# A change to a kernel

A Trainium2 kernel in Tile for eight cores. Each change is traced through the code before it is run; then its result is given, and at the end why.

## The kernel

This version passes the check below. Lines that stand in the diff are not repeated here, as marked.

~~~python
import numpy as np
import ml_dtypes
import concourse.bass as bass
from concourse import mybir
BF = mybir.dt.bfloat16
F32 = mybir.dt.float32
ALU = mybir.AluOpType
ACTF = mybir.ActivationFunctionType
AX = mybir.AxisListType
D = 128
H = 16
HD = 8
# ... lines 13 to 19 stand in the diff
KEEP = 50
ISQ = 1.0 / float(np.sqrt(8.0))
GROUPS = [(24, 0, 0, 1), (40, 24, 0, 1), (64, 0, 1, 2)]
def input_shard_spec():
    return {
        "x": (("core_a", "core_b"), None, None),
        "ctx_1024": (("core_a", "core_b"), None, None),
    }
def _const_tables():
    a = np.zeros((8, 128, 384), np.float32)
    b = np.zeros((8, 128, 256 + 128 + 128 + 256 + 128 + 256), np.float32)
    t = np.arange(128)[:, None]
    j = np.arange(128)[None, :]
    for pid in range(8):
        par = pid % 2
        r = np.arange(64)
        tok = 2 * r + par
        strict = ((j < t) & (j > 0)).astype(np.float32)
        sel = (t == tok[None, :]).astype(np.float32)
        lneg = -(t < tok[None, :]).astype(np.float32)
        a[pid] = np.concatenate([np.eye(128), strict, sel, lneg], 1)
        first = np.ones((128, 128)) * (j > 0)
        smask1 = np.concatenate([first, (j < t).astype(np.float32)], 1)
        cz = (j > tok[:, None])
        def rows(m):
            o = np.zeros((128, m.shape[1]), np.float32)
            o[: m.shape[0]] = m
            return o
        pen0 = rows(cz[:24] * MASKED)
        pen1 = rows(cz[24:] * FAR)
        penb = rows(np.concatenate([np.zeros((64, 128)), cz * FAR], 1))
        eye = (j == tok[:, None])
        ney1 = rows((1 - eye[24:]) * MASKED)
        neyb = rows(np.concatenate([np.ones((64, 128)), 1 - eye], 1) * MASKED)
        b[pid] = np.concatenate([smask1, pen0, pen1, penb, ney1, neyb], 1)
    return a.astype(ml_dtypes.bfloat16), b.astype(ml_dtypes.bfloat16)
def kernel(tc, ins, outs):
    nc = tc.nc
    V, S, G, T, SP = nc.vector, nc.scalar, nc.gpsimd, nc.tensor, nc.sync
    out = outs[0]
    ta, tb = _const_tables()
    dca = nc.inline_tensor(ta, name="cst_a")
    dcb = nc.inline_tensor(tb, name="cst_b")
    from contextlib import ExitStack
# ... lines 64 to 80 stand in the diff
    S.dma_start(out=wa[:], in_=ins["L0_attn_w_attn"].rearrange("(c p) i -> p c i", p=128))
    pid = SP.partition_id()
    ca = cp.tile([128, 384], BF, name="ca")
# ... lines 84 to 89 stand in the diff
    S.dma_start(out=ctxr[:], in_=ins["ctx_1024"][0, 1536:1601, :])
# ... lines 91 to 131 stand in the diff
    w3 = cp.tile([128, 10, 64], BF, name="w3")
    w2 = cp.tile([128, 5, D], BF, name="w2")
    SP.dma_start(out=w1[:, 0:8, :], in_=ins["L0_ffn_routed_w1"].rearrange("e d h -> d e h"))
    SP.dma_start(out=w1[:, 8:10, :], in_=ins["L0_ffn_shared_w1"].rearrange("e d h -> d e h"))
    SP.dma_start(out=w3[:, 0:8, :], in_=ins["L0_ffn_routed_w3"].rearrange("e d h -> d e h"))
# ... lines 137 to 244 stand in the diff
        else:
            T.matmul(pf[:n, 0:128], lhsT=lneg[:, 0:n], rhs=s1[:, 0:128], start=True, stop=False)
# ... lines 247 to 304 stand in the diff
                    T.matmul(o, lhsT=s0[:], rhs=lr, start=False, stop=False)
                else:
# ... lines 307 to 429 stand in the diff
        cc.remote_dma_broadcast_einops(every[:], mine[:], remote_sem=recv, repeat="R p g f -> S p g R f")
        cc.wait_inc(recv, 16, acquire=[every[:]])
    ov = out[:, :, :].rearrange("b (r two) d -> r b (two d)", two=2)
    engs = [SP, S, SP]
    for gi, r0 in ((0, 0), (1, 24), (2, 64)):
        n = GROUPS[gi][0]
        engs[gi].dma_start(out=ov[r0:r0 + n], in_=every[:n, gi, :, :].rearrange("p (b two) d -> p b (two d)", two=2))
    es.close()
~~~

## The check

Each version is built for the chip and then run in the instruction-level simulator with its race detector on. The run must end, and the outputs must be finite and agree with the reference within bounds. A version can fail by a data race, a semaphore race, a deadlock, NaN or inf, wrong values, a read of memory that it has not written, or a refusal by the build. The simulator fills memory that was never written with NaN and refuses most reads of bytes that still belong to an earlier tile. Tile gives a tile its slot at its first write; tiles of one tag take their slots in the order in which the code first writes them, while other ready work may be reordered; a deadlock over slots is found when the kernel is built.

## Change 1, to the kernel above

~~~diff
--- before.py
+++ after.py
@@ -13,7 +13,7 @@
 NCTX = 1601
 NKT = 13
 EPS = 1e-5
-MASKED = -32768.0
+MASKED = -1.0e30
 FAR = -3.3e38
 TAKEN = -3.0e38
 PADV = -2.0e38
@@ -64,17 +64,32 @@
     es = ExitStack()
     cp = es.enter_context(tc.sbuf_pool(name="cp", bufs=1))
     wk = es.enter_context(tc.sbuf_pool(name="wk", bufs=2))
-    pp = es.enter_context(tc.sbuf_pool(name="pp", bufs=1))
     pb = es.enter_context(tc.sbuf_pool(name="pb", bufs=4))
     psc = es.enter_context(tc.psum_pool(name="psc", bufs=2))
     pso = es.enter_context(tc.psum_pool(name="pso", bufs=1))
-    psm = es.enter_context(tc.psum_pool(name="psm", bufs=3))
+    psx = es.enter_context(tc.psum_pool(name="psx", bufs=1))
+    pss = es.enter_context(tc.psum_pool(name="pss", bufs=2))
+    pools = {"c": (psc, 2), "o": (pso, 1), "x": (psx, 1), "s": (pss, 1)}
     def bc(ap, shape):
         return ap.to_broadcast(shape)
-    def misc(shape, dt=F32):
-        n = 512 if dt == F32 else 1024
-        t = psm.tile([128, n], dt, name="misc", tag="misc")
-        return t
+    def ps(tag, dt=F32):
+        pool, banks = pools[tag]
+        return pool.tile([128, banks * (512 if dt == F32 else 1024)], dt, name=f"ps_{tag}", tag=f"ps_{tag}")
+    hmask = cp.tile([128, H], F32, name="hmask")
+    G.memset(hmask[:], ISQ)
+    G.affine_select(out=hmask[:], in_=hmask[:], pattern=[[-HD, H]], compare_op=ALU.is_ge, fill=0.0, base=0, channel_multiplier=1)
+    G.affine_select(out=hmask[:], in_=hmask[:], pattern=[[HD, H]], compare_op=ALU.is_ge, fill=0.0, base=HD - 1, channel_multiplier=-1)
+    mhalf = cp.tile([128, 2], F32, name="mhalf")
+    G.memset(mhalf[:], -0.5)
+    brow = cp.tile([128, 7, D], BF, name="brow")
+    V.memset(brow[:], 0.0)
+    rrow = cp.tile([128, 8], BF, name="rrow")
+    V.memset(rrow[:], 0.0)
+    ones = cp.tile([128, 64], BF, name="ones")
+    V.memset(ones[:], 1.0)
+    negone = cp.tile([128, 64], BF, name="negone")
+    V.memset(negone[:], -1.0)
+    S.preload_act_table_set("exp_and_others")
     x_sb = cp.tile([128, 2, D], BF, name="x_sb")
     SP.dma_start(out=x_sb[:], in_=ins["x"][0].rearrange("(t p) d -> p t d", p=128))
     wa = cp.tile([128, 3, D], BF, name="wa")
@@ -84,6 +99,7 @@
     SP.dma_start(out=ca[:], in_=dca[bass.ds(pid, 1), :, :].rearrange("o p f -> (o p) f"))
     ident, smask0 = ca[:, 0:128], ca[:, 128:256]
     sel, lneg = ca[:, 256:320], ca[:, 320:384]
+    S.dma_start(out=brow[0:1, 0:3, :], in_=ins["L0_attn_b_attn"].rearrange("(o c d) -> o c d", o=1, c=3))
     ctxm = cp.tile([128, 12, D], BF, name="ctxm")
     SP.dma_start(out=ctxm[:], in_=ins["ctx_1024"][0, 0:1536, :].rearrange("(p k) d -> p k d", k=12))
     ctxr = cp.tile([65, D], BF, name="ctxr")
@@ -91,41 +107,37 @@
     wx = cp.tile([128, 5, D], BF, name="wx")
     SP.dma_start(out=wx[:, 0, :], in_=ins["L0_xattn_Wk"][:, :])
     SP.dma_start(out=wx[:, 1, :], in_=ins["L0_xattn_Wv"][:, :])
-    S.dma_start(out=wx[:, 2, :], in_=ins["L0_attn_w_proj"][:, :])
     cb = cp.tile([128, 1152], BF, name="cb")
     SP.dma_start(out=cb[:], in_=dcb[bass.ds(pid, 1), :, :].rearrange("o p f -> (o p) f"))
     smask1, pen0, pen1 = cb[:, 0:256], cb[:, 256:384], cb[:, 384:512]
     penb, ney1, neyb = cb[:, 512:768], cb[:, 768:896], cb[:, 896:1152]
+    SP.dma_start(out=wx[:, 2, :], in_=ins["L0_attn_w_proj"][:, :])
     SP.dma_start(out=wx[:, 3, :], in_=ins["L0_xattn_Wq"][:, :])
     SP.dma_start(out=wx[:, 4, :], in_=ins["L0_xattn_Wo"][:, :])
-    bcol = cp.tile([128, 6], BF, name="bcol")
-    ba = ins["L0_attn_b_attn"].rearrange("(c p) -> p c", p=128)
-    G.dma_start(out=bcol[:, 0:3], in_=ba)
-    for k, nm in enumerate(("L0_xattn_bq", "L0_xattn_bk", "L0_xattn_bv")):
-        G.dma_start(out=bcol[:, 3 + k:4 + k], in_=ins[nm].rearrange("(p o) -> p o", o=1))
-    brow = cp.tile([128, 2, D], BF, name="brow")
-    G.memset(brow[:], 0.0)
-    ones = cp.tile([128, 64], BF, name="ones")
-    G.memset(ones[:], 1.0)
-    negone = cp.tile([128, 64], BF, name="negone")
-    G.memset(negone[:], -1.0)
-    rrow = cp.tile([128, 8], BF, name="rrow")
-    G.memset(rrow[:], 0.0)
-    G.dma_start(out=brow[0:1, 0, :], in_=ins["L0_attn_b_proj"].rearrange("(o d) -> o d", o=1))
-    G.dma_start(out=brow[0:1, 1, :], in_=ins["L0_xattn_bo"].rearrange("(o d) -> o d", o=1))
+    for k, nm in ((3, "L0_xattn_bq"), (4, "L0_xattn_bk"), (5, "L0_xattn_bv"), (6, "L0_xattn_bo")):
+        G.dma_start(out=brow[0:1, k, :], in_=ins[nm].rearrange("(o d) -> o d", o=1))
+    prow = cp.tile([128, D], BF, name="prow")
+    G.memset(prow[:], 0.0)
+    G.dma_start(out=prow[0:1, :], in_=ins["L0_attn_b_proj"].rearrange("(o d) -> o d", o=1))
     G.dma_start(out=rrow[0:1, :], in_=ins["L0_ffn_router_b"].rearrange("(o d) -> o d", o=1))
-    hmask = cp.tile([128, H], F32, name="hmask")
-    G.memset(hmask[:], ISQ)
-    G.affine_select(out=hmask[:], in_=hmask[:], pattern=[[-HD, H]], compare_op=ALU.is_ge, fill=0.0, base=0, channel_multiplier=1)
-    G.affine_select(out=hmask[:], in_=hmask[:], pattern=[[HD, H]], compare_op=ALU.is_ge, fill=0.0, base=HD - 1, channel_multiplier=-1)
+    va = cp.tile([128, 2, 8, 17], BF, name="va")
+    G.memset(va[:, :, :, 16:17], 1.0)
+    vc = cp.tile([128, NKT, 8, 17], BF, name="vc")
+    G.memset(vc[:, :, :, 16:17], 1.0)
+    work, mk = {}, {}
+    for gi in (1, 2):
+        w = GROUPS[gi][3] * 128
+        work[gi] = cp.tile([128, w + 8], F32, name=f"work{gi}")
+        G.memset(work[gi][:, w:w + 8], PADV)
+        mk[gi] = cp.tile([128, w], BF, name=f"mk{gi}")
+        G.memset(mk[gi][:], 0.0)
+    mk[0] = pen0
     hm = {}
     for r in (4, 2):
         t = cp.tile([128, H // r, r], F32, name=f"hmx{r}")
         G.tensor_copy(t[:], hmask[:].rearrange("p (a r) -> p a r", r=r))
         o = cp.tile([128, r], F32, name=f"hm{r}")
-        V.tensor_reduce(o[:], t[:].rearrange("p a r -> p r a"), AX.X, ALU.max)
-        V.tensor_scalar(o[:], o[:], 0.0, None, ALU.is_gt)
-        hm[r] = o
+        hm[r] = (t, o)
     rw = cp.tile([128, 8], BF, name="rw")
     G.dma_start(out=rw[:], in_=ins["L0_ffn_router_w"][:, :])
     w1 = cp.tile([128, 10, 64], BF, name="w1")
@@ -137,108 +149,130 @@
     SP.dma_start(out=w3[:, 8:10, :], in_=ins["L0_ffn_shared_w3"].rearrange("e d h -> d e h"))
     SP.dma_start(out=w2[:, 0:4, :], in_=ins["L0_ffn_routed_w2"].rearrange("e h d -> (e h) d").rearrange("(a q) d -> q a d", q=128))
     SP.dma_start(out=w2[:, 4, :], in_=ins["L0_ffn_shared_w2"].rearrange("e h d -> (e h) d"))
-    def layernorm(src, n, t, name):
-        st = wk.tile([128, 6], F32, name="ln_st", tag="ln_st")
-        V.bn_stats(st[:n], src)
-        mv = wk.tile([128, 2], F32, name="ln_mv", tag="ln_mv")
-        V.bn_aggr(mv[:n], st[:n])
-        rs = wk.tile([128, 1], F32, name="ln_rs", tag="ln_rs")
-        S.activation(rs[:n], mv[:n, 1:2], ACTF.Ln, bias=epsc[:n], scale=1.0)
-        S.activation(rs[:n], rs[:n], ACTF.Exp, scale=-0.5)
+    identf = cp.tile([128, 64], F32, name="identf")
+    G.tensor_copy(identf[:], ident[:, 0:64])
+    def ln_stats(srcs, n):
+        k = len(srcs)
+        st = wk.tile([128, k, 6], F32, name="ln_st", tag="ln_st")
+        mv = wk.tile([128, k, 2], F32, name="ln_mv", tag="ln_mv")
+        for t, s in enumerate(srcs):
+            V.bn_stats(st[:n, t, :], s)
+            V.bn_aggr(mv[:n, t, :], st[:n, t, :])
+        rs = wk.tile([128, k], F32, name="ln_rs", tag="ln_rs")
+        G.tensor_scalar(rs[:n], mv[:n, :, 1], EPS, None, ALU.add)
+        G.tensor_tensor(rs[:n], rs[:n], mhalf[:n, 0:k], ALU.pow)
+        return mv, rs
+    def layernorm(src, n, name):
+        mv, rs = ln_stats([src], n)
         xn = wk.tile([128, D], BF, name=name, tag="xn")
-        V.tensor_scalar(xn[:n], src, mv[:n, 0:1], rs[:n], ALU.subtract, ALU.mult)
+        V.tensor_scalar(xn[:n], src, mv[:n, 0, 0:1], rs[:n, 0:1], ALU.subtract, ALU.mult)
         return xn
-    epsc = cp.tile([128, 1], F32, name="epsc")
-    V.memset(epsc[:], EPS)
-    S.preload_act_table_set("natural_log_exp_and_others")
-    xn1 = [layernorm(x_sb[:, t, :], 128, t, f"xn1_{t}") for t in range(2)]
-    pt = misc([128, 384], BF)
+    mv, rs = ln_stats([x_sb[:, 0, :], x_sb[:, 1, :]], 128)
+    xn1 = cp.tile([128, 2, D], BF, name="xn1")
+    for t in range(2):
+        V.tensor_scalar(xn1[:, t, :], x_sb[:, t, :], mv[:, t, 0:1], rs[:, t:t + 1], ALU.subtract, ALU.mult)
+    pt = ps("c", BF)
     for c in range(3):
         T.transpose(pt[:, c * 128:(c + 1) * 128], wa[:, c, :], ident)
     waT = cp.tile([128, 3, D], BF, name="waT")
     S.copy(waT[:].rearrange("p a b -> p (a b)"), pt[:, 0:384])
-    pt = misc([128, 256], BF)
+    bcf = cp.tile([128, 6], F32, name="bcf")
+    pbc = ps("s")
+    for c in range(3):
+        T.matmul(pbc[:, c:c + 1], lhsT=brow[:, c, :], rhs=ones[:, 0:1], start=True, stop=True)
+    S.copy(bcf[:, 0:3], pbc[:, 0:3])
+    pt = ps("x", BF)
     for t in range(2):
-        T.transpose(pt[:, t * 128:(t + 1) * 128], xn1[t][:], ident)
+        T.transpose(pt[:, t * 128:(t + 1) * 128], xn1[:, t, :], ident)
     xnT = cp.tile([128, 256], BF, name="xnT")
     V.tensor_copy(xnT[:], pt[:, 0:256])
-    po = misc([128, 128])
+    po = ps("s")
     for t in range(2):
-        T.matmul(po[:, t * 64:(t + 1) * 64], lhsT=xn1[t][:], rhs=sel, start=True, stop=True)
+        T.matmul(po[:, t * 64:(t + 1) * 64], lhsT=xn1[:, t, :], rhs=sel, start=True, stop=True)
     xnTo = cp.tile([128, 128], BF, name="xnTo")
     S.copy(xnTo[:], po[:, 0:128])
-    pq = misc([128, 256])
-    T.matmul(pq[:, 0:256], lhsT=waT[:, 0, :], rhs=xnT[:], start=True, stop=True)
-    pk = misc([128, 256])
-    T.matmul(pk[:, 0:256], lhsT=waT[:, 1, :], rhs=xnT[:], start=True, stop=True)
-    bcf = cp.tile([128, 6], F32, name="bcf")
-    V.tensor_copy(bcf[:], bcol[:])
+    pqk = ps("o")
+    T.matmul(pqk[:, 0:256], lhsT=waT[:, 1, :], rhs=xnT[:], start=True, stop=True)
+    T.matmul(pqk[:, 256:512], lhsT=waT[:, 0, :], rhs=xnT[:], start=True, stop=True)
+    pqo = ps("c")
+    T.matmul(pqo[:, 0:128], lhsT=waT[:, 0, :], rhs=xnTo[:], start=True, stop=True)
+    kT = cp.tile([128, 256], BF, name="kT")
+    S.activation(kT[:], pqk[:, 0:256], ACTF.Identity, bias=bcf[:, 1:2], scale=1.0)
     q0T = cp.tile([128, 256], BF, name="q0T")
-    V.tensor_scalar(q0T[:], pq[:, 0:256], bcf[:, 0:1], hmask[:, 0:1], ALU.add, ALU.mult)
-    kT = cp.tile([128, 256], BF, name="kT")
-    S.activation(kT[:], pk[:, 0:256], ACTF.Identity, bias=bcf[:, 1:2], scale=1.0)
-    pqo = misc([128, 128])
-    T.matmul(pqo[:, 0:128], lhsT=waT[:, 0, :], rhs=xnTo[:], start=True, stop=True)
-    ps = misc([128, 384])
-    T.matmul(ps[:, 0:128], lhsT=q0T[:, 0:128], rhs=kT[:, 0:128], start=True, stop=True)
-    T.matmul(ps[:, 128:384], lhsT=q0T[:, 128:256], rhs=kT[:], start=True, stop=True)
-    s0 = cp.tile([128, 128], BF, name="s0")
-    V.scalar_tensor_tensor(s0[:], ps[:, 0:128], 0.0, smask0, ALU.max, ALU.mult)
-    def build_bd(src_ps, bias, n, name):
-        bd = wk.tile([128, H, n], BF, name=name)
-        V.scalar_tensor_tensor(
+    V.tensor_scalar(q0T[:], pqk[:, 256:512], bcf[:, 0:1], hmask[:, 0:1], ALU.add, ALU.mult)
+    def build_bd(eng, src_ps, bias, n, name):
+        bd = cp.tile([128, H, n], BF, name=name)
+        if eng is G:
+            G.tensor_tensor(bd[:], bc(src_ps.unsqueeze(1), [128, H, n]), bc(hmask[:].unsqueeze(2), [128, H, n]), ALU.mult)
+            return bd
+        eng.scalar_tensor_tensor(
             bd[:], bc(src_ps.unsqueeze(1), [128, H, n]), bias,
             bc(hmask[:].unsqueeze(2), [128, H, n]), ALU.add, ALU.mult)
         return bd
     bds = [None] * 3
-    bds[0] = build_bd(pqo[:, 0:24], bcf[:, 0:1], 24, "bd0")
-    pv = misc([128, 256])
+    bds[0] = build_bd(V, pqo[:, 0:24], bcf[:, 0:1], 24, "bd0")
+    psr = ps("s")
+    T.matmul(psr[:, 0:128], lhsT=q0T[:, 0:128], rhs=kT[:, 0:128], start=True, stop=True)
+    T.matmul(psr[:, 128:384], lhsT=q0T[:, 128:256], rhs=kT[:], start=True, stop=True)
+    s0 = cp.tile([128, 128], BF, name="s0")
+    V.scalar_tensor_tensor(s0[:], psr[:, 0:128], 0.0, smask0, ALU.max, ALU.mult)
+    pv = ps("x")
     for t in range(2):
         T.matmul(pv[:, t * 128:(t + 1) * 128], lhsT=xnT[:, t * 128:(t + 1) * 128], rhs=waT[:, 2, :], start=True, stop=True)
-    va = cp.tile([128, 2, 8, 17], BF, name="va")
-    G.memset(va[:], 1.0)
     S.copy(va[:, :, :, 0:16], pv[:, 0:256].rearrange("p (t a b) -> p t a b", t=2, a=8))
-    bds[1] = build_bd(pqo[:, 24:64], bcf[:, 0:1], 40, "bd1")
     s1 = cp.tile([128, 256], BF, name="s1")
-    V.scalar_tensor_tensor(s1[:], ps[:, 128:384], 0.0, smask1, ALU.max, ALU.mult)
-    bds[2] = build_bd(pqo[:, 64:128], bcf[:, 0:1], 64, "bd2")
-    pt = misc([128, 640], BF)
+    V.scalar_tensor_tensor(s1[:], psr[:, 128:384], 0.0, smask1, ALU.max, ALU.mult)
+    for r in (4, 2):
+        t, o = hm[r]
+        V.tensor_reduce(o[:], t[:].rearrange("p a r -> p r a"), AX.X, ALU.max)
+        V.tensor_scalar(o[:], o[:], 0.0, None, ALU.is_gt)
+    qoT = cp.tile([128, 104], F32, name="qoT")
+    V.tensor_scalar(qoT[:], pqo[:, 24:128], bcf[:, 0:1], None, ALU.add)
+    bds[1] = build_bd(G, qoT[:, 0:40], bcf[:, 0:1], 40, "bd1")
+    bds[2] = build_bd(G, qoT[:, 40:104], bcf[:, 0:1], 64, "bd2")
+    wxT = cp.tile([128, 5, D], BF, name="wxT")
+    pt = ps("o", BF)
     for c in range(5):
         T.transpose(pt[:, c * 128:(c + 1) * 128], wx[:, c, :], ident)
-    wxT = cp.tile([128, 5, D], BF, name="wxT")
     S.copy(wxT[:].rearrange("p a b -> p (a b)"), pt[:, 0:640])
+    pbc = ps("x")
+    for c in range(3):
+        T.matmul(pbc[:, c:c + 1], lhsT=brow[:, 3 + c, :], rhs=ones[:, 0:1], start=True, stop=True)
+    V.tensor_copy(bcf[:, 3:6], pbc[:, 0:3])
     WkT, WvT, WpT, WqT, WoT = (wxT[:, c, :] for c in range(5))
-    ctxT = cp.tile([128, NKT * 128], BF, name="ctxT")
-    for a, b in ((0, 7), (7, 13)):
-        pt = misc([128, 1024], BF)
-        for k in range(a, b):
-            o = (k - a) * 128
-            if k < 12:
-                T.transpose(pt[:, o:o + 128], ctxm[:, k, :], ident)
-            else:
-                T.transpose(pt[:, o:o + 65], ctxr[:], ident[0:65, 0:65])
-        w = (b - a) * 128 if b < 13 else (b - a - 1) * 128 + 65
-        S.copy(ctxT[:, a * 128:a * 128 + w], pt[:, 0:w])
-    kcT = cp.tile([128, NKT * 128], BF, name="kcT")
-    for c in range(4):
-        a, b = c * 512, min(c * 512 + 512, NCTX)
-        pk = misc([128, 512])
-        T.matmul(pk[:, 0:b - a], lhsT=WkT, rhs=ctxT[:, a:b], start=True, stop=True)
-        S.activation(kcT[:, a:b], pk[:, 0:b - a], ACTF.Identity, bias=bcf[:, 4:5], scale=1.0)
-    vc = cp.tile([128, NKT, 8, 17], BF, name="vc")
-    G.memset(vc[:], 1.0)
-    for c in range(4):
-        tl = list(range(c * 4, min(c * 4 + 4, NKT)))
-        pv = misc([128, 512])
-        for i, k in enumerate(tl):
-            m = 128 if k < 12 else 65
-            T.matmul(pv[:m, i * 128:(i + 1) * 128], lhsT=ctxT[:, k * 128:k * 128 + m], rhs=WvT, start=True, stop=True)
-        m = 128 if tl[0] < 12 else 65
-        S.copy(vc[:m, tl[0]:tl[-1] + 1, :, 0:16], pv[:m, 0:len(tl) * 128].rearrange("p (t a b) -> p t a b", t=len(tl), a=8))
+    def attn_pv(po, ptile, n, vv, first, last, rows=128):
+        r = 4 if n <= 32 else 2
+        wv = (r // 2) * 17
+        for q in range(16 // r):
+            m = 128 if q * r * n + 128 <= 16 * n else r * n
+            T.matmul(po[:m, q * wv:(q + 1) * wv], lhsT=ptile[:rows, q * r * n:q * r * n + m],
+                     rhs=vv[:rows, q * (r // 2):(q + 1) * (r // 2), :].rearrange("p a b -> p (a b)"),
+                     start=(first and q == 0), stop=last, skip_group_check=True)
+    def attn_out(po, n, bv, wT, row, extras, tag):
+        r = 4 if n <= 32 else 2
+        rn = r * n
+        pr = po[:, 0:136].rearrange("p (a b) -> p a b", b=17)
+        rc = wk.tile([128, 8], F32, name="rc", tag="rc" + tag)
+        V.reciprocal(rc[:rn], pr[:rn, :, 16])
+        y = wk.tile([128, 8, 16], BF, name="y", tag="y" + tag)
+        V.tensor_tensor(y[:rn], pr[:rn, :, 0:16], bc(rc[:rn].unsqueeze(2), [rn, 8, 16]), ALU.mult)
+        pt = ps(tag, BF)
+        T.transpose(pt[:, 0:rn], y[:rn].rearrange("p a b -> p (a b)"), ident[:rn, :rn])
+        ym = wk.tile([128, r, n], BF, name="ym", tag="ym" + tag)
+        V.scalar_tensor_tensor(ym[:], pt[:, 0:rn].rearrange("p (r n) -> p r n", r=r), bv,
+                               bc(hm[r][1][:].unsqueeze(2), [128, r, n]), ALU.add, ALU.mult)
+        px = ps(tag)
+        T.matmul(px[:n, 0:D], lhsT=ones[:, 0:n], rhs=row, start=True, stop=False)
+        for l, rh in extras:
+            T.matmul(px[:n, 0:D], lhsT=l, rhs=rh, start=False, stop=False)
+        for m in range(r):
+            T.matmul(px[:n, 0:D], lhsT=ym[:, m, :], rhs=wT, start=False, stop=(m == r - 1))
+        return px
+    x1s, bdx = [None] * 3, [None] * 3
     def keep_mask(gi):
         n, off, tile_, kts = GROUPS[gi]
         w = kts * 128
-        pf = misc([128, 256])
+        pf = ps("s")
         if kts == 1:
             T.matmul(pf[:n, 0:128], lhsT=lneg[:, off:off + n], rhs=s0[:], start=True, stop=True)
             pen, ney = pen1, ney1
@@ -247,58 +281,27 @@
             T.matmul(pf[:n, 0:128], lhsT=negone[:, 0:n], rhs=s0[:], start=False, stop=True)
             T.matmul(pf[:n, 128:256], lhsT=lneg[:, 0:n], rhs=s1[:, 128:256], start=True, stop=True)
             pen, ney = penb, neyb
-        work = cp.tile([128, w + 8], F32, name=f"work{gi}")
-        G.memset(work[:, w:w + 8], PADV)
-        mk = cp.tile([128, w], BF, name=f"mk{gi}")
-        G.memset(mk[:], 0.0)
-        V.tensor_tensor(work[:n, 0:w], pf[:n, 0:w], pen[:n, :], ALU.add)
+        wr = work[gi]
+        V.tensor_tensor(wr[:n, 0:w], pf[:n, 0:w], pen[:n, :], ALU.add)
         for r in range((KEEP + 7) // 8):
             mx = wk.tile([128, 8], F32, name=f"mx{gi}", tag=f"mx{gi}")
-            V.max(mx[:n], work[:n])
+            V.max(mx[:n], wr[:n])
             left = KEEP - 8 * r
             if left < 8:
                 V.memset(mx[:n, left:8], PADV)
-            V.match_replace(work[:n], mx[:n], work[:n], TAKEN)
-        V.scalar_tensor_tensor(mk[:n, :], work[:n, 0:w], TAKEN, ney[:n, :], ALU.not_equal, ALU.mult)
-        return mk
-    def attn_pv(po, ptile, kt, n, vv, first, last, rows=128):
-        r = 4 if n <= 32 else 2
-        wv = (r // 2) * 17
-        for q in range(16 // r):
-            T.matmul(po[:, q * wv:(q + 1) * wv], lhsT=ptile[:rows, q * r * n:q * r * n + 128],
-                     rhs=vv[:rows, q * (r // 2):(q + 1) * (r // 2), :].rearrange("p a b -> p (a b)"),
-                     start=(first and q == 0), stop=last, skip_group_check=True)
-    def attn_out(po, n, bv, wT, brow_i, extra):
-        r = 4 if n <= 32 else 2
-        rn = r * n
-        pr = po[:, 0:136].rearrange("p (a b) -> p a b", b=17)
-        rc = wk.tile([128, 8], F32, name="rc", tag="rc")
-        V.reciprocal(rc[:rn], pr[:rn, :, 16])
-        y = wk.tile([128, 8, 16], BF, name="y", tag="y")
-        V.tensor_tensor(y[:rn], pr[:rn, :, 0:16], bc(rc[:rn].unsqueeze(2), [rn, 8, 16]), ALU.mult)
-        pt = misc([128, rn], BF)
-        T.transpose(pt[:, 0:rn], y[:rn].rearrange("p a b -> p (a b)"), ident[:rn, :rn])
-        ym = wk.tile([128, r, n], BF, name="ym", tag="ym")
-        V.scalar_tensor_tensor(ym[:], pt[:, 0:rn].rearrange("p (r n) -> p r n", r=r), bv,
-                               bc(hm[r][:].unsqueeze(2), [128, r, n]), ALU.add, ALU.mult)
-        px = misc([128, D])
-        T.matmul(px[:n, 0:D], lhsT=ones[:, 0:n], rhs=brow[:, brow_i, :], start=True, stop=False)
-        if extra is not None:
-            T.matmul(px[:n, 0:D], lhsT=extra[0], rhs=extra[1], start=False, stop=False)
-        for m in range(r):
-            T.matmul(px[:n, 0:D], lhsT=ym[:, m, :], rhs=wT, start=False, stop=(m == r - 1))
-        return px
-    def self_attn(gi, mk):
+            V.match_replace(wr[:n], mx[:n], wr[:n], TAKEN)
+        V.scalar_tensor_tensor(mk[gi][:n, :], wr[:n, 0:w], TAKEN, ney[:n, :], ALU.not_equal, ALU.mult)
+    def self_attn(gi):
         n, off, tile_, kts = GROUPS[gi]
         hb = 16 if n <= 32 else 8
         bd = bds[gi]
-        po = pso.tile([128, 512], F32, name="po", tag="po")
+        w = hb * n
         pts = []
         for kt in range(kts):
-            sc = psc.tile([128, 2, 512], F32, name="sc", tag="sc")
-            w = hb * n
+            pt = pb.tile([128, 16 * n], BF, name=f"psf{gi}", tag=f"psf{gi}")
             for b in range(16 // hb):
-                o = sc[:, b, 0:w]
+                sc = ps("s")
+                o = sc[:, 0:w]
                 T.matmul(o, lhsT=kT[:, kt * 128:(kt + 1) * 128], rhs=bd[:, b * hb:(b + 1) * hb, :], start=True, stop=False)
                 lr = bc(lneg[:, off:off + n].unsqueeze(1), [128, hb, n])
                 if kts == 1:
@@ -307,123 +310,151 @@
                     T.matmul(o, lhsT=s1[:, kt * 128:(kt + 1) * 128], rhs=lr, start=False, stop=False)
                     if kt == 0:
                         T.matmul(o, lhsT=s0[:], rhs=bc(negone[:, 0:n].unsqueeze(1), [128, hb, n]), start=False, stop=False)
-                T.matmul(o, lhsT=mk[:, kt * 128:(kt + 1) * 128], rhs=bc(ident[:, 0:n].unsqueeze(1), [128, hb, n]), start=False, stop=True)
-            pt = pb.tile([128, 16 * n + 64], BF, name=f"psf{gi}", tag=f"p{gi}")
-            G.memset(pt[:, 16 * n:], 0.0)
-            S.activation(pt[:, 0:16 * n].rearrange("p (b w) -> p b w", w=w), sc[:, 0:16 // hb, 0:w], ACTF.Exp)
+                T.matmul(o, lhsT=mk[gi][:, kt * 128:(kt + 1) * 128], rhs=bc(ident[:, 0:n].unsqueeze(1), [128, hb, n]), start=False, stop=True)
+                S.activation(pt[:, b * w:(b + 1) * w], o, ACTF.Exp)
             pts.append(pt)
+        po = ps("s")
         for kt in range(kts):
-            attn_pv(po, pts[kt], kt, n, va[:, kt], kt == 0, kt == kts - 1)
-        px = attn_out(po, n, bcf[:, 2:3], WpT, 0, (sel[:, off:off + n], x_sb[:, tile_, :]))
-        x1 = pp.tile([128, D], F32, name=f"x1_{gi}")
+            attn_pv(po, pts[kt], n, va[:, kt], kt == 0, kt == kts - 1)
+        px = attn_out(po, n, bcf[:, 2:3], WpT, prow[:], [(sel[:, off:off + n], x_sb[:, tile_, :])], "s")
+        xn = layernorm(px[:n, 0:D], n, "xn2")
+        x1 = cp.tile([128, D], F32, name=f"x1_{gi}")
         V.tensor_copy(x1[:n], px[:n, 0:D])
-        xn = layernorm(px[:n, 0:D], n, 0, "xn2")
-        pt = misc([128, n], BF)
+        x1s[gi] = x1
+        pt = ps("s", BF)
         T.transpose(pt[:, 0:n], xn[:n], ident[:n, :n])
         xt = wk.tile([128, n], BF, name="xt2", tag="xt2")
         V.tensor_copy(xt[:, 0:n], pt[:, 0:n])
-        pq = misc([128, n])
+        pq = ps("s")
         T.matmul(pq[:, 0:n], lhsT=WqT, rhs=xt[:, 0:n], start=True, stop=True)
-        bd2 = build_bd(pq[:, 0:n], bcf[:, 3:4], n, f"bdx{gi}")
-        return x1, bd2
-    def cross_attn(gi, bd, x1):
+        bdx[gi] = build_bd(V, pq[:, 0:n], bcf[:, 3:4], n, f"bdx{gi}")
+    ctxT = cp.tile([128, NKT * 128], BF, name="ctxT")
+    kcT = cp.tile([128, NKT * 128], BF, name="kcT")
+    def ctx_prep():
+        pt = ps("c", BF)
+        for k in range(NKT):
+            o = k * 128
+            if k < 12:
+                T.transpose(pt[:, o:o + 128], ctxm[:, k, :], ident)
+            else:
+                T.transpose(pt[:, o:o + 65], ctxr[:], ident[0:65, 0:65])
+            if k == 5:
+                S.copy(ctxT[:, 0:768], pt[:, 0:768])
+        S.copy(ctxT[:, 768:NCTX], pt[:, 768:NCTX])
+        for a, b in ((0, 1024), (1024, NCTX)):
+            pk = ps("c")
+            for c in range(a, b, 512):
+                e = min(c + 512, b)
+                T.matmul(pk[:, c - a:e - a], lhsT=WkT, rhs=ctxT[:, c:e], start=True, stop=True)
+            S.activation(kcT[:, a:b], pk[:, 0:b - a], ACTF.Identity, bias=bcf[:, 4:5], scale=1.0)
+        for tl in (range(0, 7), range(7, 12), range(12, 13)):
+            pv = ps("c")
+            m = 128 if tl[0] < 12 else 65
+            for i, k in enumerate(tl):
+                T.matmul(pv[:m, i * 128:(i + 1) * 128], lhsT=ctxT[:, k * 128:k * 128 + m], rhs=WvT, start=True, stop=True)
+            S.copy(vc[:m, tl[0]:tl[-1] + 1, :, 0:16], pv[:m, 0:len(tl) * 128].rearrange("p (t a b) -> p t a b", t=len(tl), a=8))
+    def cross_attn(gi):
         n = GROUPS[gi][0]
+        bd = bdx[gi]
         hb = 16 if n <= 32 else 8
         nb = 16 // hb
         upt = 2 // nb
         w = hb * n
-        po = pso.tile([128, 512], F32, name="po", tag="po")
+        po = ps("o")
         pend = []
         def flush(keep):
             while len(pend) > keep:
                 kt, p, rows = pend.pop(0)
-                attn_pv(po, p, kt, n, vc[:, kt], kt == 0, kt == NKT - 1, rows)
+                attn_pv(po, p, n, vc[:, kt], kt == 0, kt == NKT - 1, rows)
         for k0 in range(0, NKT, upt):
             kk = list(range(k0, min(k0 + upt, NKT)))
             rows = 128 if kk[0] < 12 else 65
-            sc = psc.tile([128, 2, 512], F32, name="sc", tag="sc")
+            sc = ps("c")
             for i, k in enumerate(kk):
                 for b in range(nb):
-                    T.matmul(sc[:rows, i * nb + b, 0:w], lhsT=kcT[:, k * 128:k * 128 + rows],
+                    o = (i * nb + b) * 512
+                    T.matmul(sc[:rows, o:o + w], lhsT=kcT[:, k * 128:k * 128 + rows],
                              rhs=bd[:, b * hb:(b + 1) * hb, :], start=True, stop=True)
-            p = pb.tile([128, upt, 16 * n + 64], BF, name=f"px{gi}", tag=f"px{gi}")
-            G.memset(p[:, :, 16 * n:], 0.0)
-            nk = len(kk)
-            if nb == 2:
-                S.activation(p[:rows, 0, 0:16 * n].rearrange("p (b w) -> p b w", w=w), sc[:rows, :, 0:w], ACTF.Exp)
-            else:
-                S.activation(p[:rows, 0:nk, 0:16 * n], sc[:rows, 0:nk, 0:w], ACTF.Exp)
+            p = pb.tile([128, upt, 16 * n], BF, name=f"px{gi}", tag=f"px{gi}")
+            m = len(kk) * nb
+            S.activation(p[:rows, 0:len(kk), :].rearrange("p u (b w) -> p (u b) w", w=w),
+                         sc[:rows].rearrange("p (b w) -> p b w", w=512)[:, 0:m, 0:w], ACTF.Exp)
             flush(upt)
             for i, k in enumerate(kk):
                 pend.append((k, p[:, i, :], rows))
         flush(0)
-        px = attn_out(po, n, bcf[:, 5:6], WoT, 1, None)
-        x2 = pp.tile([128, D], F32, name=f"x2_{gi}")
-        V.tensor_tensor(x2[:n], px[:n, 0:D], x1[:n], ALU.add)
-        return x2
+        return po
+    def cross_out(gi, po):
+        n = GROUPS[gi][0]
+        px = attn_out(po, n, bcf[:, 5:6], WoT, brow[:, 6, :], [(identf[:n, 0:n], x1s[gi][:n])], "x")
+        return px
     mine = cp.tile([64, 3, D], BF, name="mine")
     G.memset(mine[:], 0.0)
-    def moe(gi, x2):
+    def moe(gi, px, tag):
         n = GROUPS[gi][0]
-        xn = layernorm(x2[:n], n, 0, "xn3")
-        pt = misc([128, n], BF)
+        xn = layernorm(px[:n, 0:D], n, "xn3")
+        x2 = cp.tile([128, D], F32, name=f"x2_{gi}")
+        S.copy(x2[:n], px[:n, 0:D])
+        pt = ps(tag, BF)
         T.transpose(pt[:, 0:n], xn[:n], ident[:n, :n])
         xt = wk.tile([128, n], BF, name="xt3", tag="xt3")
         V.tensor_copy(xt[:, 0:n], pt[:, 0:n])
-        pl = misc([128, 8])
+        if tag == "x" and n <= 40:
+            pa = ps("x")
+            pl, p1, p3 = pa[:, 0:8], pa[:, 8:8 + 5 * n], pa[:, 8 + 5 * n:8 + 10 * n]
+        else:
+            pa, pb_ = ps("c"), ps("c")
+            pl, p1, p3 = pa[:, 0:8], pa[:, 512:512 + 5 * n], pb_[:, 0:5 * n]
         T.matmul(pl[:n, 0:8], lhsT=ones[:, 0:n], rhs=rrow[:], start=True, stop=False)
         T.matmul(pl[:n, 0:8], lhsT=xt[:, 0:n], rhs=rw[:], start=False, stop=True)
-        p1 = misc([128, 5 * n])
-        p3 = misc([128, 5 * n])
         for a in range(5):
             T.matmul(p1[:, a * n:(a + 1) * n], lhsT=w1[:, 2 * a:2 * a + 2, :].rearrange("p a b -> p (a b)"), rhs=xt[:, 0:n], start=True, stop=True)
         for a in range(5):
             T.matmul(p3[:, a * n:(a + 1) * n], lhsT=w3[:, 2 * a:2 * a + 2, :].rearrange("p a b -> p (a b)"), rhs=xt[:, 0:n], start=True, stop=True)
-        lg = wk.tile([128, 8], F32, name="lg", tag="lg")
-        V.tensor_copy(lg[:n], pl[:n, 0:8])
-        work = wk.tile([128, 16], F32, name="rwk", tag="rwk")
-        G.memset(work[:, 8:16], PADV)
+        th = wk.tile([128, 5 * n], F32, name="th", tag="th")
+        S.activation(th[:, 0:5 * n], p1[:, 0:5 * n], ACTF.Tanh, scale=0.5)
+        lg = wk.tile([128, 16], F32, name="lg", tag="lg")
+        V.tensor_copy(lg[:n, 0:8], pl[:n, 0:8])
         mx = wk.tile([128, 8], F32, name="rmx", tag="rmx")
-        V.max(mx[:n], lg[:n])
+        V.max(mx[:n], lg[:n, 0:8])
         nm = wk.tile([128, 1], F32, name="rnm", tag="rnm")
         V.tensor_scalar(nm[:n], mx[:n, 0:1], -1.0, None, ALU.mult)
+        ge = wk.tile([128, 8], F32, name="rge", tag="rge")
+        S.activation(ge[:n], lg[:n, 0:8], ACTF.Exp, bias=nm[:n], scale=1.0)
         V.memset(mx[:n, 2:8], PADV)
-        V.tensor_copy(work[:n, 0:8], lg[:n])
-        V.match_replace(work[:n], mx[:n], work[:n], TAKEN)
-        ge = wk.tile([128, 8], F32, name="rge", tag="rge")
-        S.activation(ge[:n], lg[:n], ACTF.Exp, bias=nm[:n], scale=1.0)
+        V.match_replace(lg[:n, 8:16], mx[:n], lg[:n, 0:8], TAKEN)
         gs = wk.tile([128, 1], F32, name="rgs", tag="rgs")
-        V.scalar_tensor_tensor(ge[:n], work[:n, 0:8], TAKEN, ge[:n], ALU.is_equal, ALU.mult, accum_out=gs[:n])
+        V.scalar_tensor_tensor(ge[:n], lg[:n, 8:16], TAKEN, ge[:n], ALU.is_equal, ALU.mult, accum_out=gs[:n])
         V.reciprocal(gs[:n], gs[:n])
         gt = wk.tile([128, 8, 64], BF, name="rgt", tag="rgt")
-        V.tensor_scalar(gt[:n], bc(ge[:n].unsqueeze(2), [n, 8, 64]), gs[:n], None, ALU.mult)
-        ex = wk.tile([128, 5 * n], F32, name="ex", tag="ex")
-        S.activation(ex[:, 0:5 * n], p1[:, 0:5 * n], ACTF.Exp, scale=-1.0)
+        S.activation(gt[:n], bc(ge[:n].unsqueeze(2), [n, 8, 64]), ACTF.Copy, scale=gs[:n])
         sl = wk.tile([128, 5 * n], F32, name="sl", tag="sl")
-        V.tensor_scalar(sl[:, 0:5 * n], ex[:, 0:5 * n], 1.0, None, ALU.add)
-        V.reciprocal(sl[:, 0:5 * n], sl[:, 0:5 * n])
-        V.tensor_tensor(sl[:, 0:5 * n], sl[:, 0:5 * n], p1[:, 0:5 * n], ALU.mult)
+        V.scalar_tensor_tensor(sl[:, 0:5 * n], th[:, 0:5 * n], 1.0, p1[:, 0:5 * n], ALU.add, ALU.mult)
         hh = wk.tile([128, 5 * n], BF, name="hh", tag="hh")
-        V.tensor_tensor(hh[:, 0:5 * n], sl[:, 0:5 * n], p3[:, 0:5 * n], ALU.mult)
-        pg = misc([128, 4 * n])
+        V.scalar_tensor_tensor(hh[:, 0:5 * n], sl[:, 0:5 * n], 0.5, p3[:, 0:5 * n], ALU.mult, ALU.mult)
+        pg = ps(tag)
         for a in range(4):
             T.matmul(pg[:, a * n:(a + 1) * n], lhsT=gt[:n, 2 * a:2 * a + 2, :].rearrange("p a b -> p (a b)"), rhs=ident[:n, 0:n], start=True, stop=True)
         V.tensor_tensor(hh[:, 0:4 * n], hh[:, 0:4 * n], pg[:, 0:4 * n], ALU.mult)
-        py = misc([128, D])
-        for a in range(5):
-            T.matmul(py[:n, 0:D], lhsT=hh[:, a * n:(a + 1) * n], rhs=w2[:, a, :], start=(a == 0), stop=(a == 4))
+        py = ps(tag)
+        for i, a in enumerate((4, 0, 1, 2, 3)):
+            T.matmul(py[:n, 0:D], lhsT=hh[:, a * n:(a + 1) * n], rhs=w2[:, a, :], start=(i == 0), stop=(i == 4))
         V.tensor_tensor(mine[:n, gi, :], py[:n, 0:D], x2[:n], ALU.add)
-    st0 = self_attn(0, pen0)
-    mk1 = keep_mask(1)
-    x2 = cross_attn(0, st0[1], st0[0])
-    st1 = self_attn(1, mk1)
-    mk2 = keep_mask(2)
-    moe(0, x2)
-    x2 = cross_attn(1, st1[1], st1[0])
-    st2 = self_attn(2, mk2)
-    moe(1, x2)
-    x2 = cross_attn(2, st2[1], st2[0])
-    moe(2, x2)
+    self_attn(0)
+    ctx_prep()
+    keep_mask(1)
+    self_attn(1)
+    keep_mask(2)
+    self_attn(2)
+    po0 = cross_attn(0)
+    px0 = cross_out(0, po0)
+    po1 = cross_attn(1)
+    moe(0, px0, "x")
+    px1 = cross_out(1, po1)
+    po2 = cross_attn(2)
+    moe(1, px1, "x")
+    px2 = cross_out(2, po2)
+    moe(2, px2, "c")
     every = cp.tile([64, 3, 8, D], BF, name="every")
     with tc.collective(replica_groups=[list(range(8))], shared_outs=[every[:]], sems=1) as cc:
         (recv,) = cc.sems
~~~

### Trace

1. Hunks in order.
- MASKED goes from -32768 to -1e30 in the bf16 tables.
- Pools: `pp` and `psm` go; `psx` (1 buf) and `pss` (2 bufs) come; `ps(tag)` replaces `misc`. hmask, mhalf, brow and ones move up; the table set becomes `exp_and_others`.
- Loads: biases become rows of `brow` and `prow`; va, vc, work and mk are allocated early.
- LayerNorm uses a GpSimd `pow`; the set-up uses tags c, s, x and o; `build_bd` gains a GpSimd arm.
- `attn_pv`, `attn_out`, `keep_mask` and `self_attn` change; `ctx_prep` and `cross_out` are new; `moe` uses tanh; the call order changes.

2. PSUM space. c is 2 slots × 2 banks = 4, o is 1, x is 1, s is 2 × 1 = 2. The sum is 8, exactly the eight banks per partition. SBUF's largest additions are six bd tiles, 2·16·128·2 = 8192 bytes, and the pb rings, about 36 KB; nothing is near the limit.

3. Names. Does any use of `misc`, `epsc`, `bcol` or `pp` survive? The new layernorm uses `EPS` directly, x1 and x2 come from `cp`, and biases come from `bcf`. The old local `ps = misc(...)`, which would have shadowed the helper, is now `psr`. `pb_` does not shadow `pb`. No stale name is left in the printed lines.

4. Set-up slots. Can a first write wait on a later release?
- Tag s: pbc in slot 0 is read by `S.copy(bcf[:, 0:3]...)`; po is in slot 1; psr reuses slot 0 after that copy.
- Tag o: pqk is read into kT and q0T before the wx transposes write.
- Tag x: the xn transposes, then pv, then the second pbc, each read before the next is written.
- Tag c: the wa transposes, then pqo, then `ctx_prep`; pqo's last reader, qoT, precedes the first pk.
All waits point backwards in the code.

5. Bias rows. `brow` is zeroed, then partition 0 is loaded, so `brow[:, c, :]` against a column of ones gives the bias as a column. Columns 0:3 of bcf are written before kT reads 1:2, and 3:6 before bdx and kcT. The S-queue load of b_attn does not cast; the input dtype is not printed, but x and the weights already load to bf16 through SP and S without a cast.

6. hm. Each `o` is now allocated early and filled later by `V.tensor_reduce(o[:], ...)` and `is_gt`, before `self_attn(0)` reads `hm[r][1]`. Written before read.

7. LayerNorm on GpSimd. `mv[:n, :, 1]`, rs and mhalf are all SBUF, so the engine's ban on PSUM is kept. mhalf is -0.5 over 2 columns and k is 1 or 2. The base is variance plus 1e-5, positive, so pow is finite. The Trainium skill does not say whether GpSimd takes a two-tensor pow; no printed line forbids it.

8. build_bd on GpSimd. bds[1] and bds[2] read qoT, an SBUF copy of pqo with the bias already added, times hmask. Widths 0:40 and 40:104 match n = 40 and 64.

9. attn_pv without padding. Does the last head group read past the tile, or leave read rows unwritten?
- n=24: r·n=96, tile 384. q=0,1,2 end at 128, 224, 320, so m=128; q=3 would end at 416, so m=96 and it ends at 384.
- n=40: r·n=80, tile 640. q=6 ends at 608; q=7 takes m=80 and ends at 640.
- n=64: q=7 ends at 1024 exactly.
Readers use `pr[:rn]`, with 96, 80 or 128 rows, all written. The only start is q=0 of the first tile with m=128, which clears all four quadrants of the bank. Later q's write disjoint columns and overwrite there, the single-`first_mm` idiom the PSUM page of the Trainium skill gives. The extra rows hold the next head's finite data.

10. The mask constant. Masked scores get -1e30·1 plus zeros from the other identity rows; 0·(-1e30) is -0, not NaN. Exp gives 0. Each row keeps its diagonal, through pen0 for group 0 or ney's zero for the others, so the denominator is positive. FAR and TAKEN are unchanged, and padding at PADV still sits above them. mk rows n..127 stay zero from the early memset.

11. self_attn on tag s. Widths per bank are 384, 320 and 512, within 512. po, pt, px, pt, pq alternate two slots: px takes po's after y is computed; pq takes px's after layernorm and x1 read it. The keep_mask calls lie between these sequences.

12. ctx_prep. 12·128+65 = 1601 bf16 columns fit 2048, and 256-byte transposes do not cross a bank. S copies 0:768 while k=6 wants the same bank: a collision? Tile orders two engines on one bank of a tensor. pk pieces start at 0 and 512; pv with seven blocks has its boundary at block 4, column 512. vc's tile 12 is filled on 65 rows only, and those are the rows read.

13. cross_attn. sc outputs start at multiples of 512. For n=24, m is 2, and 1 on the last trip (k=12, 65 rows). For n=40 or 64, m=2. (u b) merges since 16n = nb·w. pend holds at most a preceding tile beside the current one; pb has four. po1's first write waits for cross_out(0)'s reads, which come earlier in the code.

14. cross_out. The residual enters as fp32 identf × x1, both fp32 and both n rows; it adds inside the group opened by the bias row. x1's rows are written in self_attn.

15. moe, tag x. px is read by layernorm and `S.copy(x2...)` before pt. pa holds 8+10n: 248 or 408 columns, one bank. The pl group closes before the p1 starts clear bits, so no open sum is lost. pa is last read by hh, before pg's first write; pg is read before py.
Tag c: pt, pa, pb_, pg, py over two slots; pb_ takes pt's after xt; pg takes pa's after sl; py takes pb_'s after hh.

16. Values. (tanh(x/2)+1)·x·0.5·p3 is silu(x)·p3. Router: nm reads mx before `V.memset(mx[:n, 2:8], PADV)`; the match now writes lg 8:16 with no PADV to match, so only the top two become TAKEN. Gates are normalised by gs. Each Vector op has one PSUM tensor input. Tanh and Exp share a set in the ScalarE page of the Trainium skill.

17. Weighing. No fault is met on any schedule. The riskiest new access is the unpadded P·V slice, closed by `m = 128 if q * r * n + 128 <= 16 * n else r * n`. What remains open is builder acceptance of the GpSimd pow and the Copy with a per-partition scale. The forecast is a pass.

Verdict before the run: it passes the check (chance of passing: 77 in 100).

### Result

The version passed the check.

## Why change 1 passed

A near version read memory that it had not written, or went out of bounds:

~~~text
concourse.bass_interp.WorkerFailure: Worker process crashed during simulation: 1 (exit code 1), 2 (exit code 1), 3 (exit code 1), 4 (exit code 1), 5 (exit code 1), 6 (exit code 1), 7 (exit code 1), 8 (exit code 1)
Worker 1 raised RuntimeError: Attempt to read data for sbuf tensor wxT_256 (id: 51) accessed memory that's uninitialized
(The other workers' errors are in this exception's `raised`, and on stderr.)
~~~

From that version to this one:

~~~diff
--- before.py
+++ after.py
@@ -232,4 +232,12 @@
     bds[2] = build_bd(G, qoT[:, 40:104], bcf[:, 0:1], 64, "bd2")
     wxT = cp.tile([128, 5, D], BF, name="wxT")
+    pt = ps("o", BF)
+    for c in range(5):
+        T.transpose(pt[:, c * 128:(c + 1) * 128], wx[:, c, :], ident)
+    S.copy(wxT[:].rearrange("p a b -> p (a b)"), pt[:, 0:640])
+    pbc = ps("x")
+    for c in range(3):
+        T.matmul(pbc[:, c:c + 1], lhsT=brow[:, 3 + c, :], rhs=ones[:, 0:1], start=True, stop=True)
+    V.tensor_copy(bcf[:, 3:6], pbc[:, 0:3])
     WkT, WvT, WpT, WqT, WoT = (wxT[:, c, :] for c in range(5))
     def attn_pv(po, ptile, n, vv, first, last, rows=128):
@@ -324,8 +332,4 @@
     kcT = cp.tile([128, NKT * 128], BF, name="kcT")
     def ctx_prep():
-        pt = ps("o", BF)
-        for c in range(5):
-            T.transpose(pt[:, c * 128:(c + 1) * 128], wx[:, c, :], ident)
-        S.copy(wxT[:].rearrange("p a b -> p (a b)"), pt[:, 0:640])
         pt = ps("c", BF)
         for k in range(NKT):
@@ -338,8 +342,4 @@
                 S.copy(ctxT[:, 0:768], pt[:, 0:768])
         S.copy(ctxT[:, 768:NCTX], pt[:, 768:NCTX])
-        pbc = ps("x")
-        for c in range(3):
-            T.matmul(pbc[:, c:c + 1], lhsT=brow[:, 3 + c, :], rhs=ones[:, 0:1], start=True, stop=True)
-        V.tensor_copy(bcf[:, 3:6], pbc[:, 0:3])
         for a, b in ((0, 1024), (1024, NCTX)):
             pk = ps("c")
~~~

The place that could most easily have broken is the order in which `wxT` and `bcf[:, 3:6]` are filled. `self_attn(0)` is called before `ctx_prep()`. It reads `WpT` inside `attn_out`, then `WqT` in `T.matmul(pq[:, 0:n], lhsT=WqT, ...)`, and `bcf[:, 3:4]` in the `build_bd` that makes `bdx`. In this version `S.copy(wxT[:].rearrange("p a b -> p (a b)"), pt[:, 0:640])` and `V.tensor_copy(bcf[:, 3:6], pbc[:, 0:3])` stand in the set-up code, before that call, so Tile finds a write to order each read after.

The near version had both inside `ctx_prep`, after `self_attn(0)`. Its message, a read of uninitialized `wxT`, fits exactly: `WkT, WvT, WpT, WqT, WoT` are only views of a tile not yet written. The message names the tile but not the reading instruction; the first reader in code order is the `WpT` matmul of `self_attn(0)`. The late `bcf[:, 3:6]` would have been a second unwritten read, not run.

The deciding rule comes from the code and the message: Tile's dependencies follow the traced order, so a read traced ahead of the only write gets nothing to wait for.

The trace in hindsight. The forecast was right. Step 5 closes half of the deciding order: `bcf` columns "3:6 before bdx and kcT". For `wxT` no step sets the copy ahead of the `WpT` and `WqT` reads in `self_attn(0)`; step 4 mentions the wx transposes only for their slot.

Step 11 holds: po, pt, px, pt, pq alternate over two slots, which puts pq in the slot of po and px. Two details of the trace are false, and neither touches the forecast. Step 1 says that `mhalf` moves up, but it is new. Step 2 calls the bd tiles and the `pb` rings additions, but both stood in the kernel before, and the `pb` tiles lose 64 padding columns for each key tile they hold; its byte counts and its conclusion stand.

Steps 7 and 17 left the GpSimd `pow` and the `ACTF.Copy` with `scale=gs[:n]` open. The pass settles both for the build and simulator; the chip is not run.

To carry over. When a change moves set-up work into a helper or reorders the calls, list for each shared tile, views included, the first read in traced order, and check that its write is traced earlier.
